# A change to a kernel

A Trainium2 kernel in Tile for eight cores. Each change is traced through the code before it is run; then its result is given, and at the end why.

## The inputs

The reference program's inputs, by name, type and shape, before any split over the cores:

~~~text
L0_attn_x: bfloat16 [8, 512, 128]
L0_ffn_gate_weight: bfloat16 [64, 128]
L0_ffn_e_bias: bfloat16 [64]
L0_ffn_w1: bfloat16 [64, 64, 128]
L0_ffn_w2: bfloat16 [64, 128, 64]
L0_ffn_w3: bfloat16 [64, 64, 128]
L0_ffn_shared_gate: bfloat16 [128, 128]
L0_ffn_shared_up: bfloat16 [128, 128]
L0_ffn_shared_down: bfloat16 [128, 128]
~~~

## The kernel

This version passes the check below.

~~~python
import ml_dtypes
import numpy as np
import concourse.bass as bass
from concourse import mybir
BF = mybir.dt.bfloat16
FP16 = mybir.dt.float16
F32 = mybir.dt.float32
ACT = mybir.ActivationFunctionType
ALU = mybir.AluOpType
AX = mybir.AxisListType
GROUPS = [list(range(8))]
def input_shard_spec():
    a = ("core_a", "core_b", "hbm")
    return {
        "L0_attn_x": (a, None, None),
        "L0_ffn_w1": (a, None, None),
        "L0_ffn_w2": (a, None, None),
        "L0_ffn_w3": (a, None, None),
    }
def kernel(tc, ins, outs):
    nc = tc.nc
    x, gate, ebias = ins["L0_attn_x"], ins["L0_ffn_gate_weight"], ins["L0_ffn_e_bias"]
    w1, w2, w3 = ins["L0_ffn_w1"], ins["L0_ffn_w2"], ins["L0_ffn_w3"]
    sg, su, sd = ins["L0_ffn_shared_gate"], ins["L0_ffn_shared_up"], ins["L0_ffn_shared_down"]
    out = outs[0]
    bf = ml_dtypes.bfloat16
    ident = np.eye(128, dtype=np.float32)
    c = np.arange(896)[None, :]
    ustep = (c - 384 >= np.arange(128)[:, None]).astype(np.float32)
    cb_np = np.concatenate([ustep, np.repeat(np.eye(128)[:, :64], 64, axis=1)], axis=1).astype(bf)
    p = np.arange(128)
    rmask = np.stack([((p % 32) // 8 == r).astype(np.float32) for r in range(4)], axis=1)
    tiny = np.broadcast_to(-(np.arange(64) + 1) * 1e-20, (128, 64)).astype(np.float32)
    hmask = (p[:, None] // 8 == np.arange(16)[None, :]).astype(np.float32)
    ca_np = np.concatenate([ident.astype(bf), np.concatenate([rmask, hmask], axis=1).view(bf)], axis=1)
    cf_np = np.concatenate([tiny, ident], axis=1).astype(np.float32)
    lt_np = (np.arange(8)[None, :] < np.arange(8)[:, None]).astype(np.float32)
    ca_d = nc.inline_tensor(ca_np, name="ca_tab")
    cb_d = nc.inline_tensor(cb_np, name="cb_tab")
    cf_d = nc.inline_tensor(cf_np, name="cf_tab")
    lt_d = nc.inline_tensor(lt_np, name="lt_tab")
    wk_d = nc.dram_tensor("wk_dram", [64, 512], BF)
    from contextlib import ExitStack
    BANK = 2048
    NPE = 0
    with ExitStack() as es:
        cp = es.enter_context(tc.sbuf_pool(name="const", bufs=1))
        wp = es.enter_context(tc.sbuf_pool(name="work", bufs=2))
        pp = es.enter_context(tc.psum_pool(name="pp", bufs=1))
        def ptile(shape, dt, tag, bank, bufs=1):
            return pp.tile(shape, dt, name=tag, tag=tag, offset=bank * BANK, bufs=bufs)
        def rt(shape, dt=F32):
            return ptile(shape, dt, "rt", 6, 2)
        nmh = cp.tile([128, 1], F32, name="nmh")
        nc.gpsimd.memset(nmh[:], -0.5)
        zero = cp.tile([128, 512], BF, name="zero")
        nc.vector.memset(zero[:], 0.0)
        def warm(n, width=512):
            pz = rt([128, 512])
            for _ in range(n):
                nc.tensor.matmul(pz[:, 0:width], zero[:, 0:128], zero[:, 0:width], start=True, stop=True)
        warm(5)
        ca = cp.tile([128, 168], BF, name="ca")
        nc.scalar.dma_start(out=ca[:], in_=ca_d[:, :])
        x_sb = cp.tile([128, 4, 128], BF, name="x_sb")
        nc.sync.dma_start(out=x_sb[:], in_=x[0].rearrange("(k p) d -> p k d", p=128))
        cf = cp.tile([128, 192], F32, name="cf")
        nc.sync.dma_start(out=cf[:], in_=cf_d[:, :])
        idb = ca[:, 0:128]
        rm, hm = ca[:, 128:136].bitcast(F32), ca[:, 136:168].bitcast(F32)
        tiny_t, idf = cf[:, 0:64], cf[:, 64:192]
        graw = cp.tile([64, 128], BF, name="graw")
        nc.sync.dma_start(out=graw[:], in_=gate[:, :])
        w13raw = cp.tile([128, 2, 4, 128], BF, name="w13raw")
        w2raw = cp.tile([128, 8, 64], BF, name="w2raw")
        nc.sync.dma_start(out=w13raw[:, 0], in_=w1.rearrange("e f h -> (e f) h").rearrange("(q p) h -> p q h", p=128))
        nc.sync.dma_start(out=w13raw[:, 1], in_=w3.rearrange("e f h -> (e f) h").rearrange("(q p) h -> p q h", p=128))
        nc.sync.dma_start(out=w2raw[:], in_=w2.rearrange("e h f -> h e f"))
        eb_b = cp.tile([128, 64], BF, name="eb_b")
        nc.sync.dma_start(out=eb_b[:], in_=ebias[:].unsqueeze(0).broadcast_to([128, 64]))
        sraw = cp.tile([128, 3, 128], BF, name="sraw")
        nc.sync.dma_start(out=sraw[:, 0], in_=sg[:, :])
        nc.sync.dma_start(out=sraw[:, 1], in_=su[:, :])
        nc.sync.dma_start(out=sraw[:, 2], in_=sd[:, :])
        cb = cp.tile([128, 896], BF, name="cb")
        nc.sync.dma_start(out=cb[:], in_=cb_d[:, 0:896])
        ust = cb[:, 0:896]
        sel = cp.tile([64, 4096], BF, name="sel")
        nc.sync.dma_start(out=sel[:], in_=cb_d[0:64, 896:4992])
        pid = nc.sync.partition_id()
        lt = cp.tile([64, 8], F32, name="lt")
        nc.sync.dma_start(out=lt[:], in_=lt_d[bass.ds(pid, 1), :].broadcast_to([64, 8]))
        xT = cp.tile([128, 512], BF, name="xT")
        pt = ptile([128, 512], BF, "tt", 4)
        for k in range(4):
            nc.tensor.transpose(pt[:, k * 128 : (k + 1) * 128], x_sb[:, k], idb)
        xm = cp.tile([128, 4, 512], BF, name="xm")
        musum = cp.tile([128, 1], F32, name="musum")
        nc.scalar.activation(xT[:], pt[:], ACT.Copy, accum_out=musum[:])
        nc.vector.tensor_scalar(xm[:, 0], pt[:], rm[:, 0:1], None, ALU.mult)
        warm(2)
        muf = cp.tile([128, 16], F32, name="muf")
        mub = cp.tile([128, 2, 16], BF, name="mub")
        nc.vector.tensor_scalar(muf[:], hm, musum[:], 1.0 / 512, ALU.mult, ALU.mult)
        nc.vector.tensor_copy(mub[:, 0], muf[:])
        nc.vector.tensor_tensor(mub[:, 1], muf[:], mub[:, 0], ALU.subtract)
        V = cp.tile([128, 64, 9], FP16, name="V")
        ck = cp.tile([128, 64], F32, name="ck")
        PE = {mybir.EngineType.PE}
        def prep_values():
            for r in range(1, 4):
                nc.vector.tensor_scalar(xm[:, r], xT[:], rm[:, r : r + 1], None, ALU.mult)
            pkey = rt([128, 4, 16])
            for k in range(4):
                for c in range(2):
                    nc.tensor.matmul(pkey[:, k], xT[:, k * 128 : (k + 1) * 128], mub[:, c], start=(c == 0), stop=(c == 1))
            nc.scalar.activation(ck[:], pkey[:].rearrange("p k h -> p (k h)"), ACT.Exp, scale=-1.0)
            nc.vector.tensor_copy(V[:, :, 8], ck[:])
            nc.vector.tensor_tensor(
                V[:, :, 0:8],
                x_sb[:].rearrange("p k (h d) -> p (k h) d", d=8),
                ck[:].unsqueeze(2).broadcast_to([128, 64, 8]),
                ALU.mult,
            )
        wmine = cp.tile([128, 3, 512], BF, name="wmine")
        wall = cp.tile([128, 8, 3, 512], BF, name="wall")
        sT = cp.tile([128, 3, 128], BF, name="sT")
        gT = cp.tile([128, 64], F32, name="gT")
        ebp = cp.tile([128, 64], F32, name="ebp")
        def prep_weights():
            for m in range(3):
                ptw = rt([128, 512], BF)
                for q in range(4):
                    src = w13raw[:, m, q] if m < 2 else w2raw[:].rearrange("p e f -> p (e f)")[:, q * 128 : (q + 1) * 128]
                    nc.tensor.transpose(ptw[:, q * 128 : (q + 1) * 128], src, idb)
                    if q == 1:
                        yield
                nc.vector.tensor_copy(wmine[:, m], ptw[:])
                yield
            pts = rt([128, 512], BF)
            for m in range(3):
                nc.tensor.transpose(pts[:, m * 128 : (m + 1) * 128], sraw[:, m], idb)
            nc.tensor.transpose(pts[:, 384:448], graw[:], idb[0:64, 0:64])
            yield
            nc.vector.tensor_copy(sT[:], pts[:, 0:384].rearrange("p (a b) -> p a b", a=3))
            nc.vector.tensor_copy(gT[:], pts[:, 384:448])
            nc.vector.tensor_scalar(ebp[:], eb_b[:], 0.5, None, ALU.add)
            yield
            with tc.collective(replica_groups=GROUPS, shared_outs=[wall[:]], sems=1) as cc:
                (recv,) = cc.sems
                cc.remote_dma_broadcast_einops(
                    wall[:].rearrange("p r m f -> p r (m f)"),
                    wmine[:].rearrange("p m f -> p (m f)"),
                    remote_sem=recv,
                    repeat="R p f -> S p R f",
                )
                yield
                cc.wait_inc(recv, 16, acquire=[wall[:]])
            yield
        x1 = cp.tile([128, 4, 128], F32, name="x1")
        x1T = cp.tile([128, 512], BF, name="x1T")
        Msel = cp.tile([128, 4, 64], BF, name="Msel")
        wTs = cp.tile([64, 512], F32, name="wTs")
        estash = cp.tile([128, 6, 16, 128], BF, name="estash")
        stash_ix = {(1, 0): 0, (2, 0): 1, (3, 0): 2, (2, 1): 3, (3, 1): 4, (3, 2): 5}
        def ln_stats(src):
            st = wp.tile([128, 6], F32, name="st")
            nc.vector.bn_stats(st[:], src)
            mv = wp.tile([128, 2], F32, name="mv", bufs=3)
            nc.vector.bn_aggr(mv[:], st[:])
            ve = wp.tile([128, 1], F32, name="ve")
            rs = wp.tile([128, 1], F32, name="rs", bufs=3)
            nc.gpsimd.tensor_scalar(ve[:], mv[:, 1:2], 1.0, 1e-5, ALU.mult, ALU.add)
            nc.gpsimd.tensor_tensor(rs[:], ve[:], nmh[:], ALU.pow)
            return mv, rs
        def layernorm(dst, src):
            mv, rs = ln_stats(src)
            nc.vector.tensor_scalar(dst, src, mv[:, 0:1], rs[:], ALU.subtract, ALU.mult)
        units = []
        for s_, nr in ((0, 1), (1, 1), (2, 2), (3, 4)):
            for r0 in range(0, 4, nr):
                for gp in range(2):
                    units.append((s_, gp, r0, nr))
        def scores(s, gp, r0, nr, fill=0):
            nk = 4 - s
            ps = ptile([128, 2, 512], F32, "S", 0, 2)
            for b in range(fill):
                nc.tensor.matmul(ps[:, b], zero[:, 0:128], zero[:], start=True, stop=True)
            for i in range(nr):
                for jj in range(nk):
                    j = s + jj
                    for b in range(2):
                        g = 2 * gp + b
                        nc.tensor.matmul(
                            ps[:, b, (i * nk + jj) * 128 : (i * nk + jj + 1) * 128],
                            xm[32 * g : 32 * g + 32, r0 + i, j * 128 : (j + 1) * 128],
                            xT[32 * g : 32 * g + 32, s * 128 : (s + 1) * 128],
                            start=True,
                            stop=True,
                        )
            es_t = wp.tile([128, 2, 512], BF, name="es_t", bufs=5)
            nc.scalar.activation(es_t[:, :, 0 : nr * nk * 128], ps[:, :, 0 : nr * nk * 128], ACT.Exp)
            return es_t
        def keep_transposed(s, gp, r0, nr, es_t):
            nk = 4 - s
            if nk == 1:
                return
            ptt = ptile([128, nk - 1, 2, nr, 128], BF, "tt", 4)
            for jj in range(1, nk):
                for b in range(2):
                    for i in range(nr):
                        nc.tensor.transpose(ptt[:, jj - 1, b, i], es_t[:, b, (i * nk + jj) * 128 : (i * nk + jj + 1) * 128], idb)
            i0 = stash_ix[(s + 1, s)]
            h0 = 8 * gp + r0
            dst = estash[:, i0 : i0 + nk - 1, :].rearrange("p c (g r) k -> p c g r k", r=4)[:, :, 2 * gp : 2 * gp + 2, r0 : r0 + nr]
            if nr == 1:
                nc.vector.tensor_copy(dst[:, :, :, 0], ptt[:, :, :, 0])
            else:
                nc.vector.tensor_copy(dst[:, 0], ptt[:, 0])
        def pv(s, gp, r0, nr, es_t, po):
            nk = 4 - s
            for b in range(2):
                for i in range(nr):
                    h = 8 * gp + 4 * b + r0 + i
                    for j in range(4):
                        lhs = (
                            es_t[:, b, (i * nk + j - s) * 128 : (i * nk + j - s + 1) * 128]
                            if j >= s
                            else estash[:, stash_ix[(s, j)], h]
                        )
                        nc.tensor.matmul(po[:, h], lhs, V[:, j * 16 + h], start=(j == 0), stop=(j == 3))
        def route(s, po):
            rc = wp.tile([128, 16], F32, name="rc")
            nc.vector.reciprocal(rc[:], po[:, :, 8])
            att = wp.tile([128, 128], F32, name="att")
            nc.vector.tensor_tensor(
                att[:].rearrange("p (h d) -> p h d", d=8),
                po[:, :, 0:8],
                rc[:].unsqueeze(2).broadcast_to([128, 16, 8]),
                ALU.mult,
            )
            yield 0
            ys = wp.tile([128, 128], F32, name="ys", bufs=3)
            nc.vector.tensor_tensor(ys[:], att[:], x_sb[:, s], ALU.add)
            mv, rs = ln_stats(ys[:])
            yield 1
            nc.vector.tensor_scalar(x1[:, s], ys[:], mv[:, 0:1], rs[:], ALU.subtract, ALU.mult)
            yield 2
            p1 = rt([128, 128])
            nc.tensor.transpose(p1[:], x1[:, s], idf)
            yield 3
            x1Tf = wp.tile([128, 128], F32, name="x1Tf")
            nc.vector.tensor_copy(x1Tf[:], p1[:])
            if s == 3:
                nc.scalar.copy(x1T[:, s * 128 : (s + 1) * 128], p1[:])
            else:
                nc.gpsimd.tensor_copy(x1T[:, s * 128 : (s + 1) * 128], x1Tf[:])
            yield 4
            pl = rt([128, 64])
            nc.tensor.matmul(pl[:], x1Tf[:], gT[:], start=True, stop=True)
            th = wp.tile([128, 64], F32, name="th", bufs=3)
            nc.scalar.activation(th[:], pl[:], ACT.Tanh, scale=0.5)
            sc = wp.tile([128, 64], F32, name="sc", bufs=3)
            nc.gpsimd.tensor_scalar(sc[:], th[:], 0.5, 0.5, ALU.mult, ALU.add)
            yield 5
            sfc = wp.tile([128, 64], F32, name="sfc")
            nc.vector.scalar_tensor_tensor(sfc[:], th[:], 0.5, ebp[:], ALU.mult, ALU.add)
            m8 = wp.tile([128, 8, 8], F32, name="m8")
            for gidx in range(8):
                nc.vector.max(m8[:, gidx], sfc[:, gidx * 8 : (gidx + 1) * 8])
            gs = wp.tile([128, 8], F32, name="gs")
            nc.vector.tensor_tensor(gs[:], m8[:, :, 0], m8[:, :, 1], ALU.add)
            gm = wp.tile([128, 8], F32, name="gm")
            nc.vector.max(gm[:], gs[:])
            yield 6
            tmp = wp.tile([128, 64], F32, name="tmp", bufs=3)
            nc.vector.scalar_tensor_tensor(
                tmp[:].rearrange("p (a b) -> p a b", b=8),
                gs[:].unsqueeze(2).broadcast_to([128, 8, 8]),
                gm[:, 3:4],
                sfc[:].rearrange("p (a b) -> p a b", b=8),
                ALU.is_ge,
                ALU.mult,
            )
            nc.vector.tensor_tensor(tmp[:], tmp[:], tiny_t, ALU.add)
            t8 = wp.tile([128, 8], F32, name="t8", bufs=3)
            nc.vector.max(t8[:], tmp[:])
            nc.vector.tensor_scalar(Msel[:, s], tmp[:], t8[:, 7:8], None, ALU.is_ge)
            yield 7
            wu = wp.tile([128, 64], F32, name="wu", bufs=3)
            den = wp.tile([128, 1], F32, name="den")
            nc.vector.scalar_tensor_tensor(wu[:], tmp[:], t8[:, 7:8], sc[:], ALU.is_ge, ALU.mult, accum_out=den[:])
            nc.vector.tensor_scalar(den[:], den[:], 1e-20, 0.4, ALU.add, ALU.mult)
            nc.vector.reciprocal(den[:], den[:])
            nc.gpsimd.tensor_scalar(wu[:], wu[:], den[:], None, ALU.mult)
            yield 8
            pw = rt([64, 128])
            nc.tensor.transpose(pw[:], wu[:], idf)
            yield 9
            nc.scalar.copy(wTs[:, s * 128 : (s + 1) * 128], pw[:])
            yield 10
        prs = cp.tile([128, 17, 2, 512], BF, name="prs")
        def wtile(j, m):
            return sT[:, m] if j == 32 else wall[:, j // 4, m, (j % 4) * 128 : (j % 4 + 1) * 128]
        def ffn_in(q, t, pool):
            n = (t * 16 + q) % 3
            pgu = ptile([128, 2, 2, 256], F32, "S", 0, 2) if n < 2 else ptile([128, 2, 2, 256], F32, "X", 4)
            tok = slice(256 * t, 256 * t + 256)
            k = 2 if q < 16 else 1
            for m in range(2):
                for i in range(k):
                    nc.tensor.matmul(pgu[:, m, i], wtile(2 * q + i, m), x1T[:, tok], start=True, stop=True)
            sl = wp.tile([128, 2, 256], BF, name="sl", bufs=4)
            nc.scalar.activation(sl[:, 0:k], pgu[:, 0, 0:k], ACT.Silu)
            if q < 16 and pool:
                ub = wp.tile([128, 2, 256], BF, name="ub", bufs=3)
                nc.scalar.copy(ub[:], pgu[:, 1])
                nc.gpsimd.tensor_tensor(prs[:, q, :, tok], ub[:], sl[:], ALU.mult)
            else:
                nc.vector.tensor_tensor(prs[:, q, 0:k, tok], pgu[:, 1, 0:k], sl[:, 0:k], ALU.mult)
        pws = prep_weights()
        R = {}
        plan = {9: [0], 11: [0], 12: [0], 13: [0], 14: [0], 15: [0], 16: [0], 17: [1, 0], 18: [0, 1], 19: [0, 1], 20: [1], 21: [2, 1]}
        mixed = {mybir.EngineType.PE, mybir.EngineType.Activation, mybir.EngineType.DVE, mybir.EngineType.Pool}
        with tc.manual_schedule(engines=mixed):
            ets = {n: scores(*units[n]) for n in range(2)}
            prep_values()
            warm(2)
            po = {}
            for n in range(len(units) + 1):
                if n + 2 < len(units):
                    ets[n + 2] = scores(*units[n + 2], 1 if n + 2 < 20 and n > 13 else 2 if n > 13 else 0)
                if n < 3:
                    warm(1 if n else 2)
                if n < len(units):
                    keep_transposed(*units[n], ets[n])
                if n < 2:
                    warm(1)
                if n > 0:
                    u = units[n - 1]
                    if u[1] == 0 and u[2] == 0:
                        po[u[0]] = ptile([128, 16, 9], F32, "po", 5)
                    pv(*u, ets.pop(n - 1), po[u[0]])
                    if n == len(units) or units[n][0] != u[0]:
                        R[u[0]] = route(u[0], po[u[0]])
                        next(R[u[0]])
                for b in plan.get(n, []):
                    next(R[b])
                if 5 <= n < 14 or n == 21:
                    next(pws)
            nxt = iter([(q, t) for t in range(2) for q in range(17)])
            def ffn(k=1, pool=None):
                for _ in range(k):
                    ffn_in(*next(nxt), pool)
            next(R[3])
            next(R[2])
            next(R[2])
            ffn(1, True)
            next(R[2])
            next(R[1])
            next(R[3])
            next(R[3])
            next(R[2])
            ffn(1, True)
            next(R[1])
            next(R[3])
            next(R[3])
            ffn(2, True)
            next(R[2])
            next(R[2])
            next(R[3])
            next(R[3])
            ffn(1, True)
            pc = rt([64, 512])
            for s in range(4):
                nc.tensor.matmul(pc[:], Msel[:, s], ust[:, 384 - 128 * s : 896 - 128 * s], start=(s == 0), stop=(s == 3))
            cmine = cp.tile([64, 1], F32, name="cmine")
            nc.vector.tensor_copy(cmine[:], pc[:, 511:512])
            call = cp.tile([64, 8, 1], F32, name="call")
            with tc.collective(replica_groups=GROUPS, shared_outs=[call[:]], sems=1) as cc:
                (recv,) = cc.sems
                cc.remote_dma_broadcast_einops(call[:], cmine[:], remote_sem=recv, repeat="R p f -> S p R f")
                for b in (1, 2, 3):
                    next(R[b])
                ffn(1, False)
                for b in (1, 2, 3):
                    next(R[b])
                    next(R[b])
                ffn(1, False)
                cc.wait_inc(recv, 16, acquire=[call[:]])
            ffn(1, False)
        cl = cp.tile([64, 8], F32, name="cl")
        nc.vector.tensor_tensor(cl[:], call[:].rearrange("p r f -> p (r f)"), lt[:], ALU.mult)
        thr = cp.tile([64, 1], F32, name="thr")
        nc.vector.reduce_sum(thr[:], cl[:], axis=AX.X)
        nc.vector.tensor_scalar(thr[:], thr[:], -1.0, 128.5, ALU.mult, ALU.add)
        wk = cp.tile([64, 512], BF, name="wk")
        nc.vector.scalar_tensor_tensor(wk[:], pc[:], thr[:], wTs[:], ALU.is_le, ALU.mult)
        nc.sync.dma_start(out=wk_d[:, :], in_=wk[:])
        wbc = cp.tile([128, 32, 512], BF, name="wbc")
        for t in range(2):
            for q in range(NPE // 2, 16, 5):
                q1 = min(16, q + 5)
                for h in range(2):
                    nc.sync.dma_start(
                        out=wbc[64 * h : 64 * h + 64, 2 * q : 2 * q1, 256 * t : 256 * t + 256],
                        in_=wk_d[4 * q : 4 * q1, 256 * t : 256 * t + 256]
                        .rearrange("(j e) t -> e j t", e=2)[h]
                        .unsqueeze(0)
                        .broadcast_to([64, 2 * (q1 - q), 256]),
                    )
        for q, t in nxt:
            ffn_in(q, t, q % 4 == 1)
        for q in range(NPE // 2):
            pb_ = ptile([128, 2, 512], F32, "S", 0, 2)
            for i in range(2):
                j = 2 * q + i
                nc.tensor.matmul(pb_[:, i], sel[:, j * 128 : (j + 1) * 128], wk[:], start=True, stop=True)
            nc.scalar.copy(wbc[:, 2 * q : 2 * q + 2], pb_[:])
        fin = cp.tile([128, 4, 128], BF, name="fin")
        every = cp.tile([128, 8, 2, 256], BF, name="every")
        for t in range(2):
            pacc = ptile([128, 2, 128], F32, "pacc", 6, 2)
            nc.tensor.matmul(pacc[:].rearrange("p a b -> p (a b)"), zero[:, 0:128], zero[:, 0:256], start=True, stop=False, skip_group_check=True)
            for q in [16] + list(range(16)):
                if q < 16:
                    pw_ = wp.tile([128, 2, 256], BF, name="pwt", bufs=4)
                    eng = nc.gpsimd if q % 4 == 3 else nc.vector
                    eng.tensor_tensor(
                        pw_[:], prs[:, q, :, 256 * t : 256 * t + 256], wbc[:, 2 * q : 2 * q + 2, 256 * t : 256 * t + 256], ALU.mult
                    )
                for i in range(2 if q < 16 else 1):
                    for s in range(2):
                        lhs = pw_[:, i, s * 128 : (s + 1) * 128] if q < 16 else prs[:, 16, 0, 256 * t + s * 128 : 256 * t + (s + 1) * 128]
                        nc.tensor.matmul(pacc[:, s], lhs, wtile(2 * q + i, 2), start=False, stop=(q == 15 and i == 1), skip_group_check=True)
            for s in range(2):
                y2 = wp.tile([128, 128], F32, name="y2")
                nc.vector.tensor_tensor(y2[:], pacc[:, s], x1[:, 2 * t + s], ALU.add)
                layernorm(fin[:, 2 * t + s], y2[:])
            with tc.collective(replica_groups=GROUPS, shared_outs=[every[:, :, t]], sems=1) as cc:
                (recv,) = cc.sems
                cc.remote_dma_broadcast_einops(
                    every[:, :, t],
                    fin[:, 2 * t : 2 * t + 2].rearrange("p a b -> p (a b)"),
                    remote_sem=recv,
                    repeat="R p f -> S p R f",
                )
                cc.wait_inc(recv, 16, acquire=[every[:, :, t]])
            for s in range(2):
                (nc.sync if s == 0 else nc.scalar).dma_start(
                    out=out.rearrange("r (k p) d -> k p r d", p=128)[2 * t + s],
                    in_=every[:, :, t, s * 128 : (s + 1) * 128],
                )
~~~

## The check

Each version is built for the chip and then run in the instruction-level simulator with its race detector on. The run must end, and the outputs must be finite and agree with the reference within bounds. A version can fail by a data race, a semaphore race, a deadlock, NaN or inf, wrong values, a read of memory that it has not written, or a refusal by the build. The simulator fills memory that was never written with NaN and refuses most reads of bytes that still belong to an earlier tile. Tile gives a tile its slot at its first write; tiles of one tag take their slots in the order in which the code first writes them, while other ready work may be reordered; a deadlock over slots is found when the kernel is built. The race detector takes semaphore waits and drains, with what follows from them, as order. Queue order serves between TensorE's matmuls and transposes, except in the row-tile case below; on another engine it does not order a compute instruction's write after an earlier compute instruction's read, whatever the distance. It also counts as data races, when nothing orders them, two engines on one PSUM bank and 32-partition quadrant, reads included; two matmuls from different row tiles of one tiling mode into one bank and quadrant; and two Pool instructions in which different Q7 cores both read or both write the same 16 partitions, the cores being counted from each operand's start partition. A wait on an engine's compute instruction covers its earlier compute instructions. Most reads of SBUF or PSUM bytes last written under another tensor's name are refused, padding included.

## Change 1, to the kernel above

~~~diff
--- before.py
+++ after.py
@@ -50,7 +50,7 @@
         def ptile(shape, dt, tag, bank, bufs=1):
             return pp.tile(shape, dt, name=tag, tag=tag, offset=bank * BANK, bufs=bufs)
         def rt(shape, dt=F32):
-            return ptile(shape, dt, "rt", 6, 2)
+            return ptile(shape, dt, "rt", 7)
         nmh = cp.tile([128, 1], F32, name="nmh")
         nc.gpsimd.memset(nmh[:], -0.5)
         zero = cp.tile([128, 512], BF, name="zero")
@@ -91,7 +91,7 @@
         lt = cp.tile([64, 8], F32, name="lt")
         nc.sync.dma_start(out=lt[:], in_=lt_d[bass.ds(pid, 1), :].broadcast_to([64, 8]))
         xT = cp.tile([128, 512], BF, name="xT")
-        pt = ptile([128, 512], BF, "tt", 4)
+        pt = ptile([128, 512], BF, "tt", 4, 2)
         for k in range(4):
             nc.tensor.transpose(pt[:, k * 128 : (k + 1) * 128], x_sb[:, k], idb)
         xm = cp.tile([128, 4, 512], BF, name="xm")
@@ -205,7 +205,7 @@
             nk = 4 - s
             if nk == 1:
                 return
-            ptt = ptile([128, nk - 1, 2, nr, 128], BF, "tt", 4)
+            ptt = ptile([128, nk - 1, 2, nr, 128], BF, "tt", 4, 2)
             for jj in range(1, nk):
                 for b in range(2):
                     for i in range(nr):
@@ -246,7 +246,7 @@
             yield 1
             nc.vector.tensor_scalar(x1[:, s], ys[:], mv[:, 0:1], rs[:], ALU.subtract, ALU.mult)
             yield 2
-            p1 = rt([128, 128])
+            p1 = ptile([128, 128], F32, "po", 6) if s == 3 else rt([128, 128])
             nc.tensor.transpose(p1[:], x1[:, s], idf)
             yield 3
             x1Tf = wp.tile([128, 128], F32, name="x1Tf")
@@ -339,14 +339,14 @@
                 if n > 0:
                     u = units[n - 1]
                     if u[1] == 0 and u[2] == 0:
-                        po[u[0]] = ptile([128, 16, 9], F32, "po", 5)
+                        po[u[0]] = ptile([128, 16, 9], F32, "po", 6)
                     pv(*u, ets.pop(n - 1), po[u[0]])
                     if n == len(units) or units[n][0] != u[0]:
                         R[u[0]] = route(u[0], po[u[0]])
                         next(R[u[0]])
                 for b in plan.get(n, []):
                     next(R[b])
-                if 5 <= n < 14 or n == 21:
+                if 2 <= n < 11 or n == 21:
                     next(pws)
             nxt = iter([(q, t) for t in range(2) for q in range(17)])
             def ffn(k=1, pool=None):
@@ -371,7 +371,7 @@
             next(R[3])
             next(R[3])
             ffn(1, True)
-            pc = rt([64, 512])
+            pc = ptile([64, 512], F32, "pc", 6)
             for s in range(4):
                 nc.tensor.matmul(pc[:], Msel[:, s], ust[:, 384 - 128 * s : 896 - 128 * s], start=(s == 0), stop=(s == 3))
             cmine = cp.tile([64, 1], F32, name="cmine")
~~~

### Trace

**1. The hunks.**
- `rt`: from bank 6 with 2 slots (banks 6 and 7) to bank 7 with one slot.
- `pt` and `ptt`: tag "tt" goes from one slot in bank 4 to two, banks 4 and 5.
- `p1` in `route`: for `s == 3` it takes tag "po", bank 6; otherwise it stays on "rt".
- `po`: bank 5 to bank 6.
- `next(pws)`: calls move from n = 5..13 to n = 2..10; the call at n = 21 stays.
- `pc`: from "rt" to its own tag "pc" in bank 6.

**2. Bank map.** "S" is `[128, 2, 512]` F32, 4096 bytes, two slots: banks 0-3. The largest "tt" tile is s = 0, `[128, 3, 2, 1, 128]` BF, 1536 bytes; a PSUM slot is padded to one bank, so two slots fill banks 4 and 5. "X" is 4096 bytes, banks 4-5. "po" (576 bytes) and "pc" (2048) lie in bank 6, "rt" (at most 2048) in bank 7, "pacc" in banks 6 and 7. The end is 8 banks, so space holds. Tags that share bytes are now X/tt, po/pc/pacc and rt/pacc. It is enough for each such pair that its lifetimes are disjoint in code order.

**3. Does one "rt" slot deadlock inside `manual_schedule`?** The engines follow code order there, so it is enough that a new rt tile is first written after the last read of the previous one in that order. The units are 8 for s = 0, 8 for s = 1, 4 for s = 2 and 2 for s = 3, so n runs from 0 to 22.
- Start: `pkey` is written, read by the Exp into `ck`, and only then does `warm(2)` take a slot. The `pz` tiles have no reader.
- n = 0, 1 and 2: the warms come before `next(pws)`.
- `prep_weights` yields with `ptw` half written at `if q == 1`. Call 1 (n = 2) writes q = 0, 1; call 2 (n = 3) writes q = 2, 3 and copies. Between them stand `scores`, `keep_transposed` and `pv` of n = 3, and none uses rt; the warm needs `n < 3`.
- m = 1 takes n = 4 and 5, m = 2 takes n = 6 and 7, `pts` is written at n = 8 and read at n = 9. Call 9 at n = 10 opens the collective.

**4. Do the route tiles fall between these?** `R[0]` is made at n = 8 (unit 7 is the last of s = 0) and stops at yield 0, with no rt. At n = 9 the plan advances it to yield 1, statistics only, before `pts` is copied. Its `p1` appears at n = 12 and is read at n = 13; `pl` at 14 is read by Tanh in the same stage. With the old call range, `pts` would have been live from n = 11 to 12 across that `p1`; the new range removes the overlap.

Later: n = 18 `[0, 1]` writes `pw` of R[0]. n = 19 `[0, 1]` first copies `pw` into `wTs`, then writes `p1` of R[1]. n = 20 copies that `p1`. At n = 21 the plan is `[2, 1]`: R[2] reaches yield 1, then R[1] takes `pl` and reads it. No two overlap.

**5. The tail after the loop.** The states are R[1] at 5, R[2] at 1, R[3] at 0.
- R[3] to 1, R[2] to 2, R[2] to 3: `p1` of R[2] in bank 7. One `ffn` follows, on S. R[2] to 4 copies `p1`.
- R[1] to 6, R[3] to 2, R[3] to 3: `p1` of R[3], now in bank 6.
- R[2] to 5: `pl` in bank 7, read by Tanh, while the `p1` of R[3] is still unread. On a single rt slot this would have been a cycle; `if s == 3` puts that tile elsewhere.
- R[1] to 7; R[3] to 4 reads its `p1` through `nc.vector.tensor_copy` and `nc.scalar.copy`; R[3] to 5 takes `pl` in bank 7.
- In the collective each `next(R[b])` pair writes `pw` and copies it before the next b.

Every bank 7 tile is thus finished before its successor.

**6. Bank 6 lifetimes.** `po[3]` is first written at n = 21 and last read in the `att` multiply at n = 22. `p1` of R[3], the next tile of tag "po" with one slot, is written afterwards, and its 512 bytes fit the 576. Its readers stand before `pc`'s first matmul. `pc` stays live until `wk` reads it, and no "po" tile follows. For the earlier `po[s]`, `po[1]` is first written at n = 9, after R[0]'s first stage at n = 8. That order is sound.

**7. Could the wait of `pacc` on `pc` close a cycle?** `pacc` slot 0 is bank 6 and needs `pc` released, that is `wk` computed on VectorE. `wk` needs `thr`, `call`, `lt` and `wTs`, none of which comes from `pacc`. `ffn_in` uses S and X only. The wait is longer than a slot elsewhere would need, but acyclic.

**8. X over "tt".** The last `ptt` is unit 19 (s = 3 returns at `nk == 1`), copied at n = 19. The first X is the third `ffn`, where `(t * 16 + q) % 3` is 2, after the loop. Bank 5 no longer holds `po`, so X waits only for both tt slots.

**9. Accumulation bits.** The Trainium skill's PSUM page says that a starting matmul clears written bits over the whole bank on the quadrants it touches. In bank 6 the `pv` groups open and close one h at a time; the `p1` transpose comes after all of them; `pc` runs its four matmuls with nothing between them in that bank. `pacc` opens with a start over its whole width. In bank 7 the tiles are sequential. No open group loses its bits.

**10. Bank conflicts between engines.** The same page makes reads by two engines in one bank and quadrant a collision. `p1` for s = 3 is read by VectorE and ScalarE, now in bank 6; both reads are of one tile, where Tile's bank tracking serializes the pair. `pw` in bank 7 and `pc` in bank 6 stay apart. The second tt slot lies in its own bank, so PE may write it while VectorE reads the other.

**11. Earlier weight work.** At n = 2 the transposes need `w13raw`, `w2raw` at n = 6, and `sraw` and `graw` at n = 8. Their DMAs are issued before and depend on no PE work, so PE only waits. `gT` and `ebp` are written at n = 9, before use at n = 14 and 15. The broadcast at n = 10 reads `wmine` complete from n = 7; the wait with `acquire=[wall[:]]` at n = 21 precedes the first `ffn_in`, which reads `wall`. The number of calls is unchanged: 9 plus 1.

**12. Weighing.** The riskiest access is `p1` of R[3] in bank 6, between `po[3]` and `pc`; it is closed by the `att` read before it and by the two copies in stage 4 before `pc`. The single rt slot is closed by the moved range `2 <= n < 11` and by `if s == 3`, which puts the `p1` of R[3] in bank 6. No fault was found; the remaining doubt is how the builder treats explicit overlapping offsets, which the printed code already uses for X and `pacc`. The forecast is a pass.

Verdict before the run: it passes the check (chance of passing: 88 in 100).

### Result

The version passed the check.

## Why change 1 passed

A near version deadlocked:

~~~text
concourse.bass_interp.DeadlockException: Deadlock detected!
Tile rt_1007 (needed by I-1008, InstMatmult from kernel.py::260) is waiting for a slot of tag 'rt' (without tag= or offset=, a tile's tag is its name) of pool 'pp' (bufs=1); all of that tag's slots are held by rt_1005.
If the tiles on a line above must be live at the same time, raise bufs= for their tag or give some of them another tag.
If tiles on the same bytes must be live at the same time, give one of them other bytes, for example with offset= or a larger ring window.
[cut]
~~~

From that version to this one:

~~~diff
--- before.py
+++ after.py
@@ -247,5 +247,5 @@
             nc.vector.tensor_scalar(x1[:, s], ys[:], mv[:, 0:1], rs[:], ALU.subtract, ALU.mult)
             yield 2
-            p1 = rt([128, 128])
+            p1 = ptile([128, 128], F32, "po", 6) if s == 3 else rt([128, 128])
             nc.tensor.transpose(p1[:], x1[:, s], idf)
             yield 3
~~~

The tightest place is the tail after the loop, now that `rt` is one slot in bank 7. The second `next(R[3])` of the first pair there writes the `p1` of R[3]; the `next(R[2])` after it asks for `pl` by `pl = rt([128, 64])`, and only later does R[3] reach the copies that read its `p1`. With both tiles on "rt", in the fixed order of `manual_schedule`, `pl` waits for a slot whose release stands behind it: the ScalarE copy of that `p1` comes after the Tanh that reads `pl`.

The line `p1 = ptile([128, 128], F32, "po", 6) if s == 3 else rt([128, 128])` prevents this. Bank 6 is free there: `po[3]` was last read in the `att` multiply, and `pc` is first written after both copies of that `p1`.

The near version differs in that line alone. Its message has a matmul waiting for tag 'rt' with `bufs=1`, held by rt_1005. Counting from its hunk, the waiting matmul is the `pl` one; the holder is the `p1` of R[3], since the two versions differ only in where that tile lies and the `pl` of R[2] is the next rt tile after it. In the kernel before, `rt` had two slots, so both tiles could live together.

The deciding rule, from the message, is that a tile waits while all slots of its tag are held. The other rt tiles that have a reader are each read out before the next, the weight tiles through `2 <= n < 11`.

On a chip. No chip run of this version is shown, and a pass in the simulator leaves that open.

The trace in hindsight. The forecast was right. Step 5 decided it: it placed the `pl` of R[2] while the `p1` of R[3] was unread, and said a single rt slot "would have been a cycle"; the near version's deadlock bears this out. The stage counts of steps 3 to 6 recount correctly, as do the sizes 1536, 576 and 2048 and the 9 plus 1 calls. No step's conclusion is false; only the words "statistics only" in step 4 leave out the add into `ys`, which takes no rt tile either. The one doubt left open in step 12, overlapping explicit offsets between tags, is settled for this build: po, pc and pacc share bank 6 and the version passed. Fixed engine order inside `manual_schedule` was assumed in step 3; the deadlock fits it.

To carry over. When a PSUM tag inside a manual schedule drops from two slots to one, step through the interleaved generators and confirm that each tile's last read precedes the next tile's first write. For a tile moved to another bank, check the same against that bank's earlier and later tiles.
